# A change to a kernel

A Trainium2 kernel in raw Bass. Each change is traced through the code before it is run; then its result is given, and at the end why.

## The inputs

From the reference program:

~~~python
kernel_name = 'mk_seq_preln_d2_jaxref_r4_5c98be'
~~~

The reference program's inputs, by name, type and shape:

~~~text
L0_attn_x: float32 [8, 1024, 256]
L0_attn_Wq: float32 [256, 256]
L0_attn_Wk: float32 [256, 256]
L0_attn_Wv: float32 [256, 256]
L0_ffn_w_gate: float32 [704, 256]
L0_ffn_w_up: float32 [704, 256]
L0_ffn_w_down: float32 [256, 704]
L1_attn_Wq: float32 [256, 256]
L1_attn_bq: float32 [256]
L1_attn_Wk: float32 [256, 256]
L1_attn_bk: float32 [256]
L1_attn_Wv: float32 [256, 256]
L1_attn_bv: float32 [256]
L1_attn_Wo: float32 [256, 256]
L1_attn_bo: float32 [256]
L1_attn_proj: float32 [64, 16]
L1_attn_W1: float32 [1024, 256]
L1_attn_b1: float32 [1024]
L1_attn_W2: float32 [256, 1024]
L1_attn_b2: float32 [256]
L1_attn_g2: float32 [256]
L1_attn_be2: float32 [256]
L1_attn_g3: float32 [256]
L1_attn_be3: float32 [256]
L1_ffn_ln_gamma: float32 [256]
L1_ffn_ln_beta: float32 [256]
L1_ffn_fc1_q: int32 [256, 1024]
L1_ffn_fc1_scales: float32 [2, 1024]
L1_ffn_fc1_bias: float32 [1024]
L1_ffn_fc2_q: int32 [1024, 256]
L1_ffn_fc2_scales: float32 [8, 256]
L1_ffn_fc2_bias: float32 [256]
~~~

## The kernel

This version passes the check below. Parts that the changes do not touch are left out, as marked.

~~~python
from contextlib import ExitStack
import numpy as np
import concourse.bass as bass
from concourse import mybir
F32 = mybir.dt.float32
F32R = mybir.dt.float32r
I32 = mybir.dt.int32
ALU = mybir.AluOpType
ACT = mybir.ActivationFunctionType
AX = mybir.AxisListType
P = 128
B, S, D = 8, 1024, 256
KD = D // P
TB = S // P
T = B * TB
EPS = 1e-5
BANK = 512
MASKED = -1e30
BLK = 16
FF = 704
# ... lines 21 to 27 left out
class Tally:
    def __init__(self, eng, sem, per=0):
        self.eng, self.sem, self.per, self.base, self.n = eng, sem, per, 0, 0
    def turn(self, i):
# ... lines 32 to 35 left out
    def wait(self):
        self.eng.wait_ge(self.sem, self.base + self.n)
    def close(self):
        assert self.n == self.per, (self.n, self.per)
class Core:
    def __init__(self, nc, ctx):
# ... lines 42 to 44 left out
        self.ident = self.sbuf("ident", [P, P])
# ... lines 46 to 56 left out
        sem = self.sem_scope.enter_context(self.nc.semaphore(name))
# ... lines 58 to 60 left out
        before = self.sem_scope, self.sems
# ... lines 62 to 64 left out
        for sem in self.finished[1]:
# ... lines 66 to 68 left out
class Moments:
    STEPS = 6
    def __init__(self, core, name, n):
# ... lines 72 to 76 left out
        self.steps = n + self.STEPS
# ... lines 78 to 93 left out
class Fp4:
# ... lines 95 to 104 left out
    def scales(self, dve, step, v, slot):
        step.add(dve.tensor_reduce(self.amax[:, :], self.blocked(v), AX.X, ALU.max, apply_absolute_value=True))
# ... lines 107 to 122 left out
class Fp4Weights:
    PIECES = B
# ... lines 125 to 147 left out
    def vector(self, dve, tally, b, stage):
        if stage == 0:
            tally.turn(b)
# ... lines 151 to 154 left out
            dve.sem_inc(self.scaled, 1)
# ... lines 156 to 162 left out
    def divide(self, pool, b):
        pool.wait_ge(self.scaled, b + 1)
        pool.sem_inc(self.core.waited, 1)
        self.fp4.divide(pool, self.piece(b), 0).then_inc(self.divided, 1)
    def restore(self, pool, b):
        pool.wait_ge(self.rounded, b + 1)
        pool.sem_inc(self.core.waited, 1)
        self.fp4.restore(pool, self.piece(b), 0).then_inc(self.quantised, 1)
def split(dve, parts, value, step):
    hi, lo = parts
    step.add(dve.tensor_copy(hi, value))
    step.wait()
    step.add(dve.tensor_tensor(lo, value, hi.bitcast(F32), ALU.subtract))
# ... lines 176 to 179 left out
def part(pair, *index):
    return tuple(a[index] for a in pair)
def tiles_of(dram):
    return dram.rearrange("b s d -> (b s) d").rearrange("(t p) d -> p t d", p=P)
def make_constants(core, pool, made):
    ident = core.ident
    pool.memset(core.minus_half[:, :], -0.5).then_inc(made, 1)
    pool.memset(ident[:, :], 0.0).then_inc(made, 1)
    pool.wait_ge(made, 2)
    pool.affine_select(out=ident[:, :], in_=ident[:, :], compare_op=ALU.not_equal, fill=1.0,
# ... lines 190 to 194 left out
def attention_layer(core, dram, fp4_weights):
    nc = core.nc
    with ExitStack() as ctx:
        outer, core.ctx = core.ctx, ctx
        sbuf, psum, sem = core.sbuf, core.psum, core.sem
        x, ident = core.x, core.ident
        def pair(name, shape):
            return tuple(sbuf(f"a_{name}_{e}", shape, F32R) for e in ("hi", "lo"))
# ... lines 203 to 206 left out
        mask_r, ident_r = sbuf("a_mask_r", [P, P], F32R), sbuf("a_ident_r", [P, P], F32R)
# ... lines 208 to 215 left out
        probs = sbuf("a_probs", [P, 2, S])
        probsT = [pair(f"probsT{s}", [P, S]) for s in range(2)]
        neg_max = sbuf("a_neg_max", [P, TB])
        row_sum = sbuf("a_row_sum", [P, TB])
        inv_sum = sbuf("a_inv_sum", [P, TB])
        ps_score = psum("a_ps_score", [P, 4 * BANK])
        ps_turn = [psum(f"a_ps_turn{s}", [P, BANK]) for s in range(2)]
        ps_out = [psum(f"a_ps_out{s}", [P, BANK]) for s in range(2)]
        core.ctx = outer
        weights_loaded, weights_split = sem("a_weights_loaded"), sem("a_weights_split")
        x0_loaded, x_loaded = sem("a_x0_loaded"), sem("a_x_loaded")
        made, masked = sem("a_constants_made"), sem("a_mask_made")
        ln_step, next_step = sem("a_ln_step"), sem("a_next_step")
        next_var_ready, next_rstd_ready = sem("a_next_var_ready"), sem("a_next_rstd_ready")
        var_ready = sem("a_var_ready")
        rstd_ready = sem("a_rstd_ready")
        xn_ready = sem("a_xn_ready")
        turned = sem("a_turned")
        turned_hi = sem("a_turned_hi")
        turned_lo = sem("a_turned_lo")
        w_score_done, w_score_hi, w_score_lo = sem("a_w_score_done"), sem("a_w_score_hi"), sem("a_w_score_lo")
        proj_done = sem("a_proj_done")
        proj_hi, proj_lo = sem("a_proj_hi"), sem("a_proj_lo")
        score_done = sem("a_score_done")
        max_ready = sem("a_max_ready")
        probs_ready = sem("a_probs_ready")
        out_done = sem("a_out_done")
# ... lines 243 to 272 stand in the diff
                        for e in pieces:
                            front(b + 1, e[0], int(e[1:]))
                def beside(m):
                    if m == 0:
                        tile(b, "fp4", 0)
                    if 1 <= m < 5:
                        tile(b, "moments", m - 1)
                    if m == 4:
                        tile(b, "fp4", 1)
                    if m == 5:
# ... lines 283 to 304 stand in the diff
            def loop(eng):
                for m in range(7):
# ... lines 307 to 312 stand in the diff
                    body(b, False)
                body(B - 1, True)
            return loop
        block = ctx.enter_context(nc.Block())
        @block.sync
        def _(sync):
            load_x(core, sync, dram["x"], range(1), x0_loaded)
            for k, n in enumerate(("a_wq", "a_wk", "a_wvT")):
                sync.dma_start(raw[:, k], dram[n].rearrange("(c p) o -> p c o", p=P)).then_inc(weights_loaded, 16)
            load_x(core, sync, dram["x"], range(1, B), x_loaded)
            fp4_weights.load(sync, dram["f_gate"], dram["f_up"], dram["f_down"])
        @block.gpsimd
        def _(pool):
            make_constants(core, pool, made)
            pool.memset(mask[:, :], 0.0).then_inc(masked, 1)
            pool.wait_ge(masked, 1)
            pool.affine_select(out=mask[:, :], in_=mask[:, :], compare_op=ALU.is_ge, fill=MASKED,
                               base=0, pattern=[[-1, P]], channel_multiplier=1).then_inc(masked, 1)
            fp4_weights.clear(pool)
            def root(b):
                pool.wait_ge(var_ready, b + 1)
                pool.tensor_tensor(rstd[:, :], var_eps[:, :], core.minus_half[:, :], ALU.pow).then_inc(rstd_ready, 1)
                pool.wait_ge(rstd_ready, 2 * b + 1)
                pool.tensor_tensor(shift[:, :], moments.mean[:, :], rstd[:, :], ALU.mult).then_inc(rstd_ready, 1)
            def beside(b):
# ... lines 338 to 340 left out
                pool.sem_inc(core.waited, 1)
# ... lines 342 to 344 left out
                pool.sem_inc(core.waited, 1)
# ... lines 346 to 349 left out
            with pool.Fori(0, B - 1) as b:
                root(b + 1)
                beside(b)
            beside(B - 1)
        @block.vector
        def _(dve):
# ... lines 356 to 358 left out
            def take_moments(b, m):
                if m == 0:
                    step.turn(b)
                    if isinstance(b, int):
                        dve.wait_ge(x0_loaded, 16)
                    else:
                        dve.wait_ge(x_loaded, 16 * (B - 1))
                if m < 2:
                    for j in range(m * TB // 2, (m + 1) * TB // 2):
                        step.add(dve.bn_stats(moments.stats[:, j, :], x[:, bass.ds(b * TB + j, 1), :]))
                else:
                    step.wait()
                    moments.combine(dve, step, var_eps[:, :], EPS, sign=-1).then_inc(var_ready, 1)
                    step.close()
                    if isinstance(b, int):
                        split_weights()
            def split_weights():
                dve.wait_ge(weights_loaded, 48)
                for k, n in enumerate("qkv"):
                    split(dve, part(w[n], slice(None)), raw[:, k], split_tally)
                dve.wait_ge(made, 3)
                split_tally.add(dve.tensor_copy(ident_r[:, :], ident[:, :]))
                dve.wait_ge(masked, 2)
                split_tally.add(dve.tensor_copy(mask_r[:, :], mask[:, :]))
            def tile(b, what, i):
# ... lines 384 to 391 stand in the diff
                        hi, lo = part(probsT[s], slice(None), cols)
                        dve.wait_ge(turned_hi, use + 1)
                        dve.tensor_tensor(lo, ps_turn[probs_use(0, i, k) % 2][:, 0:cols.stop - cols.start],
                                          hi.bitcast(F32), ALU.subtract).then_inc(turned_lo, 1)
                elif what == "fp4":
                    fp4_weights.vector(dve, fp4_tally, b, i)
                elif what == "moments":
                    if i == 0:
                        next_tally.turn(b)
                        dve.wait_ge(x_updated, (b + 1) * TB + 2)
                        dve.sem_inc(core.waited, 1)
                    if i < 4:
                        for j in (2 * i, 2 * i + 1):
                            next_tally.add(dve.bn_stats(next_moments.stats[:, j, :], x[:, bass.ds(b * TB + j, 1), :]))
                    else:
                        next_tally.wait()
                        next_moments.combine(dve, next_tally, next_var_eps[:, :], EPS,
                                             mean=core.mean[:, bass.ds(b * TB, TB)], sign=-1).then_inc(next_var_ready, 1)
                        next_tally.close()
                elif what == "weigh":
                    dve.wait_ge(probs_ready, b * TB + i + 1)
                    dve.reciprocal(inv_sum[:, i:i + 1], row_sum[:, i:i + 1]).then_inc(inv_ready, 1)
                    dve.wait_ge(inv_ready, b * TB + i + 1)
                    dve.wait_ge(out_done, b * TB + i + 1)
                    xt = x[:, b * TB + i, :]
                    dve.scalar_tensor_tensor(xt, ps_out[s][:, 0:D], inv_sum[:, i:i + 1], xt,
                                             ALU.mult, ALU.add).then_inc(x_updated, 1)
            def front(b, what, m):
                if what == "n":
                    if m < 3:
                        take_moments(b, m)
                elif what == "w":
                    for c in range(KD):
                        dve.wait_ge(w_score_hi, c + 1)
                        dve.scalar_tensor_tensor(w_score[1][:, c, :], ps_score[:, c * BANK:c * BANK + D], D ** -0.5,
                                                 w_score[0][:, c, :].bitcast(F32), ALU.mult, ALU.subtract).then_inc(w_score_lo, 1)
                elif what == "t":
                    c, cols = xn_fill(m)
                    dve.wait_ge(turned_hi, xn_use(b, m) + 1)
                    dve.tensor_tensor(xnT[1][:, c, cols], ps_turn[m % 2][:, :], xnT[0][:, c, cols].bitcast(F32),
# ... lines 432 to 449 stand in the diff
                        cols = probs_cols(i, k)
                        act.wait_ge(turned, probs_use(b, i, k) + 1)
                        act.activation(probsT[s][0][:, cols], ps_turn[probs_use(0, i, k) % 2][:, 0:cols.stop - cols.start],
                                       ACT.Copy).then_inc(turned_hi, 1)
                elif what == "fp4" and i == 1:
                    fp4_weights.scalar(act, b)
            def front(b, what, m):
                if what == "n" and m >= 3:
                    act.wait_ge(rstd_ready, 2 * b + 2)
                    for j in range((m - 3) * TB // 4, (m - 2) * TB // 4):
                        act.activation(xn[:, j, :], x[:, b * TB + j, :], ACT.Identity, scale=rstd[:, j:j + 1],
                                       bias=shift[:, j:j + 1]).then_inc(xn_ready, 1)
                elif what == "w":
                    for c in range(KD):
                        act.wait_ge(w_score_done, c + 1)
                        act.activation(w_score[0][:, c, :], ps_score[:, c * BANK:c * BANK + D], ACT.Copy,
                                       scale=D ** -0.5).then_inc(w_score_hi, 1)
                elif what == "t":
                    c, cols = xn_fill(m)
                    act.wait_ge(turned, xn_use(b, m) + 1)
# ... lines 470 to 497 stand in the diff
                    for k in range(banks[i]):
# ... lines 499 to 505 stand in the diff
                    pe.wait_ge(x_updated, b * TB + i + 1)
                    for j in range(i + 1):
                        mm = product(pe, ps_out[s][:, 0:D], part(probsT[s], slice(None), slice(j * P, (j + 1) * P)),
                                     part(v, slice(None), j), start=(j == 0), stop=(j == i))
                    mm.then_inc(out_done, 1)
            def front(b, what, m):
                first = isinstance(b, int)
                if what == "w":
                    pe.wait_ge(weights_split, 8)
                    for c in range(KD):
                        for k in range(KD):
                            mm = product(pe, ps_score[:, c * BANK:c * BANK + D],
                                         part(w["q"], slice(None), k, slice(c * P, (c + 1) * P)),
                                         part(w["k"], slice(None), k), start=(k == 0), stop=(k == KD - 1))
                        mm.then_inc(w_score_done, 1)
                elif what == "t":
                    c, cols = xn_fill(m)
                    pe.wait_ge(xn_ready, b * TB + 4 * (m // 2) + 4)
                    wait_count(pe, turned_lo, xn_use(b, m) - 1)
                    for j in range(4):
                        mm = pe.transpose(ps_turn[m % 2][:, j * P:(j + 1) * P],
                                          xn[:, 4 * (m // 2) + j, c * P:(c + 1) * P], ident[:, :])
                    mm.then_inc(turned, 1)
# ... lines 529 to 555 stand in the diff
        eng.wait_ge(sem, value)
def pipeline(eng, turns, phases, unroll=2, between={}):
    depth = max(lag for lag, _ in phases)
    first = -(-(depth + 2) // unroll) * unroll
    end = turns - (turns - first) % unroll
    def alone(s):
        for lag, run in phases:
            if 0 <= s - lag < turns:
                run(s - lag, (s - lag) % unroll)
    for s in range(first):
        alone(s)
        if s in between:
            between[s]()
    with eng.Fori(0, (end - first) // unroll) as i:
        for k in range(unroll):
            for lag, run in phases:
                run(i * unroll + (first + k - lag), (k - lag) % unroll)
    for s in range(end, turns + depth):
        alone(s)
def fp4_layer(core, dram, weights, performer_raw):
    nc = core.nc
    with ExitStack() as ctx:
        outer, core.ctx = core.ctx, ctx
        sbuf, psum, sem = core.sbuf, core.psum, core.sem
        x, ident = core.x, core.ident
        def pair(name, shape):
            return tuple(sbuf(f"f_{name}_{e}", shape, F32R) for e in ("hi", "lo"))
        gate_w, up_w = pair("gate_w", [P, KD, FF]), pair("up_w", [P, KD, FF])
        down_w = pair("down_w", [P, KF, D])
        with ExitStack() as prep:
            core.ctx = prep
            ps_w = [core.psum(f"f_ps_w{s}", [P, BANK]) for s in range(4)]
# ... lines 588 to 591 left out
            for raw_w, w in ((weights.gate, gate_w), (weights.up, up_w)):
                for c in range(KD):
                    for r0, r1 in ((0, full), (full, KF)):
                        moves = [(raw_w[0:min(P, FF - r * P), r, c * P:(c + 1) * P], (r - r0) * P) for r in range(r0, r1)]
                        c0, c1 = r0 * P, min(FF, r1 * P)
                        fills.append((moves, P, c1 - c0, part(w, slice(None), c, slice(c0, c1))))
            for r in range(KF - 1):
                moves = [(weights.down[:, c, r * P:(r + 1) * P], c * P) for c in range(D // P)]
                fills.append((moves, P, D, part(down_w, slice(None), r)))
            moves = [(weights.down[:, c, FF - P:FF], c * P) for c in range(D // P)]
            fills.append((moves, P, D, part(down_w, slice(None), KF - 1)))
# ... lines 603 to 607 left out
            def _(dve):
                for n, (moves, rows, cols, w) in enumerate(fills):
                    dve.wait_ge(w_hi, n + 1)
                    dve.tensor_tensor(w[1], ps_w[n % 4][0:rows, 0:cols], w[0].bitcast(F32), ALU.subtract).then_inc(w_lo, 1)
# ... lines 612 to 616 left out
            def _(pe):
                pe.wait_ge(weights.quantised, weights.PIECES + 1)
                for n, (moves, rows, cols, w) in enumerate(fills):
                    wait_count(pe, w_lo, n - 3)
                    for src, at in moves:
                        mm = pe.transpose(ps_w[n % 4][0:rows, at:at + src.shape[0]], src,
                                          ident[0:src.shape[0], 0:src.shape[0]])
                    mm.then_inc(w_turned, 1)
            @block.scalar
            def _(act):
                for n, (moves, rows, cols, w) in enumerate(fills):
                    act.wait_ge(w_turned, n + 1)
                    act.activation(w[0], ps_w[n % 4][0:rows, 0:cols], ACT.Copy).then_inc(w_hi, 1)
# ... lines 630 to 640 left out
        ps_gate = psum("f_ps_gate", [P, 2, BANK])
        ps_up = psum("f_ps_up", [P, 2, BANK])
        ps_n = psum("f_ps_n", [P, G * KD * P])
        ps_h = psum("f_ps_h", [P, 2 * BANK])
# ... lines 645 to 679 left out
        def _(dve):
            n_tally, h_tally = Tally(dve, n_step, 4), Tally(dve, h_step, 4)
            n_round, h_round = Tally(dve, n_round_step, 1), Tally(dve, h_round_step, 1)
            def scales_n(t, s):
                n_tally.turn(t)
# ... lines 685 to 688 left out
                dve.sem_inc(n_scaled, 1)
            def round_n(t, s):
                n_round.turn(t)
# ... lines 692 to 702 left out
            def scales_h(t, s):
                h_tally.turn(t)
# ... lines 705 to 708 left out
                dve.sem_inc(h_scaled, 1)
            def round_h(t, s):
                h_round.turn(t)
# ... lines 712 to 770 left out
        def _(pe):
            def turn_n(t, s):
                pe.wait_ge(n_quantised, t + 1)
                wait_count(pe, n_lo, t)
                for j in range(G):
                    for c in range(KD):
                        k = j * KD + c
                        mm = pe.transpose(ps_n[:, k * P:(k + 1) * P],
                                          n_q[s][:, j * D + c * P:j * D + (c + 1) * P], ident[:, :])
                mm.then_inc(n_turned, 1)
            def widen(j, which):
                w, ps, done, read = ((gate_w, ps_gate, gate_done, silu_ready), (up_w, ps_up, up_done, h_ready))[which]
                def phase(t, s):
                    pe.wait_ge(n_lo, t + 1)
                    wait_count(pe, read, G * t + j)
                    for a in range(2):
                        for c in range(KD):
                            k = j * KD + c
                            mm = product(pe, ps[:, a, 0:FH], part(n_T[s], slice(None), slice(k * P, (k + 1) * P)),
                                         part(w, slice(None), c, slice(a * FH, (a + 1) * FH)),
# ... lines 791 to 793 left out
            def turn_h(j):
                def phase(t, s):
                    pe.wait_ge(h_quantised, t + 1)
                    wait_count(pe, h_lo, 2 * (G * t + j))
                    for c in range(KF):
                        at = j * FF + min(c * P, FF - P)
                        mm = pe.transpose(ps_h[:, c * P:(c + 1) * P], h_q[s][:, at:at + P], ident[:, :])
                    mm.then_inc(h_turned, 1)
                return phase
            def narrow(j):
                def phase(t, s):
# ... lines 805 to 808 left out
                    for c in range(KF - 1):
                        product(pe, out, part(h_T[j], slice(None), slice(c * P, (c + 1) * P)), part(down_w, slice(None), c),
# ... lines 811 to 847 left out
def performer_attention(core, dram, attn_dram, raw, mlp_raw):
    nc = core.nc
    outer = core.ctx
    with ExitStack() as ctx:
        core.ctx = ctx
        sbuf, psum = core.sbuf, core.psum
        x, ident, mean, rstd = core.x, core.ident, core.mean, core.rstd
        def pair(name, shape):
            return tuple(sbuf(f"{name}_{e}", shape, F32R) for e in ("hi", "lo"))
# ... lines 857 to 864 left out
        with ExitStack() as prep:
# ... lines 866 to 885 left out
            def _(dve):
# ... lines 887 to 890 left out
                split(dve, part(proj, slice(None)), raw.proj[:, :], step)
# ... lines 892 to 907 left out
        squares = sbuf("p_squares", [P, 2, KD, BANK])
# ... lines 909 to 925 left out
        ps_turn = psum("p_ps_turn", [P, 2 * BANK])
        ps_feat = [psum(f"p_ps_feat{s}", [P, 2 * BANK]) for s in range(2)]
        ps_a = psum("p_ps_a", [P, BANK])
        ps_b = psum("p_ps_b", [P, BANK])
        core.ctx = outer
        sem = core.sem
# ... lines 932 to 937 left out
        proj_done = sem("p_proj_done")
# ... lines 939 to 955 left out
        def _(sync):
            mlp_raw.load_w1(sync, dram)
            for s in range(2):
                sync.sem_inc(attn_stored[s], 1)
            with sync.Fori(0, B) as b:
# ... lines 961 to 964 left out
            for s in range(2):
                sync.wait_ge(attn_stored[s], 16 * B * TB // 4 + 1)
        @block.gpsimd
        def _(pool):
            def tile_of_v(i):
                return v[:, i].rearrange("p h w -> p (h w)")
            with pool.Fori(0, B) as b:
# ... lines 972 to 987 left out
        FRONT = ["t0 t1", "t2 t3 k0", "k1 k2", "k3 v0", "v1 s0 v2", "v3 s1 f0", "f1 f2", "f3 f4", "f5 f6 f7"]
        def front_pieces(slot):
            return [(e[0], int(e[1:])) for e in FRONT[slot].split()]
        def bank_of(fill):
            half, c = fill // 2, fill % 2
            return (ps_feat[half][:, c * BANK:(c + 1) * BANK], slice(half * BANK, (half + 1) * BANK), c)
        def run(tail, merged):
            def loop(eng):
                merged(None, 0)
                with eng.Fori(0, B - 1) as b:
                    tail(b, False)
                    merged(b, b + 1)
                tail(B - 1, True)
                merged(B - 1, None)
            return loop
        @block.vector
        def _(dve):
# ... lines 1005 to 1008 left out
            def statistics(b, tiles):
                if tiles[0] == 0:
                    ln.turn(b)
# ... lines 1012 to 1024 left out
            def split_proj(b, k, fill):
                bank, cols, c = bank_of(fill)
                dve.wait_ge(kq_hi, b * 8 + 4 * k + fill + 1)
                dve.scalar_tensor_tensor(kqT[1][:, c, cols], bank, bias["kq"[k]][:, c:c + 1],
                                         kqT[0][:, c, cols].bitcast(F32), ALU.add, ALU.subtract).then_inc(kq_lo, 1)
            def front(b, what, m):
                if what == "t":
                    half, c = m // 2, m % 2
                    cols = slice(half * BANK, (half + 1) * BANK)
                    dve.wait_ge(nT_hi, b * 4 + m + 1)
                    dve.tensor_tensor(nT[1][:, c, cols], ps_turn[:, c * BANK:(c + 1) * BANK],
                                      nT[0][:, c, cols].bitcast(F32), ALU.subtract).then_inc(nT_lo, 1)
                elif what == "k":
                    split_proj(b, 0, m)
                elif what == "v":
                    dve.wait_ge(proj_done, b * 12 + 4 + m + 1)
# ... lines 1041 to 1048 left out
                elif what == "f":
                    dve.wait_ge(kf_copied, b * TB + m + 1)
                    small_k.add(dve.tensor_reduce(kmax[:, m, :], kf[:, m, :].rearrange("p (h m) -> p h m", h=HEADS),
                                                  AX.X, ALU.max))
# ... lines 1053 to 1063 left out
            def merged(b_out, b_front):
                if b_out is not None:
                    small_o.turn(b_out)
                if b_front is not None:
                    small_k.turn(b_front)
                for i in range(SLOTS):
# ... lines 1070 to 1075 left out
                    if b_front is not None:
                        for what, m in front_pieces(i):
                            front(b_front, what, m)
# ... lines 1079 to 1082 left out
            def tail(b, last):
                small_k.turn(b)
                small_k.n = TB
                small_k.wait()
                small_t.turn(b)
                dve.tensor_reduce(kmax_all[:, :], kmax[:, :, :].rearrange("p t h -> p h t"),
                                  AX.X, ALU.max).then_inc(kmax_ready, 1)
                split_proj(b, 1, 0)
                dve.wait_ge(kmax_turned, b + 1)
                small_t.add(dve.tensor_reduce(stab_col[:, :], ps_b[0:HEADS, 0:P], AX.X, ALU.max))
                small_t.wait()
                dve.tensor_scalar(stab_diag[:, :], ident[0:HEADS, 0:HEADS], stab_col[:, :], None,
# ... lines 1095 to 1106 left out
                for i in range(TB):
# ... lines 1108 to 1110 left out
                    small_t.add(dve.tensor_reduce(q_shift[:, s, :], f, AX.X, ALU.max))
# ... lines 1112 to 1127 left out
                for r in range(2):
                    rows = slice(r * M, (r + 1) * M)
# ... lines 1130 to 1140 left out
        def _(act):
            act.sem_inc(attn_copied, 1)
            def project(b, k, fill):
                bank, cols, c = bank_of(fill)
                act.wait_ge(proj_done, b * 12 + 8 * k + fill + 1)
                act.activation(kqT[0][:, c, cols], bank, ACT.Identity, bias=bias["kq"[k]][:, c:c + 1])
                act.activation(squares[:, fill // 2, c, :], bank, ACT.Square,
                               bias=bias["kq"[k]][:, c:c + 1]).then_inc(kq_hi, 1)
            def front(b, what, m):
                if what == "t":
                    half, c = m // 2, m % 2
                    act.wait_ge(n_turned, b * 4 + m + 1)
                    act.activation(nT[0][:, c, half * BANK:(half + 1) * BANK], ps_turn[:, c * BANK:(c + 1) * BANK],
# ... lines 1154 to 1159 left out
            def merged(b_out, b_front):
                for i in range(SLOTS):
# ... lines 1162 to 1168 left out
                    for what, m in pieces[:1]:
                        front(b_front, what, m)
# ... lines 1171 to 1175 left out
                    for what, m in pieces[1:]:
                        front(b_front, what, m)
# ... lines 1178 to 1192 left out
        def _(pe):
            def project(name, fill):
                bank, cols, c = bank_of(fill)
                for k in range(KD):
                    mm = product(pe, bank, part(w[name], slice(None), k, slice(c * P, (c + 1) * P)),
                                 part(nT, slice(None), k, cols), start=(k == 0), stop=(k == KD - 1))
                mm.then_inc(proj_done, 1)
            def half_squares(b, ps, k, half):
                pe.wait_ge(kq_hi, b * 8 + 4 * k + 2 * half + 2)
                for j in range(4):
                    t = 4 * half + j
                    for c in range(KD):
                        mm = pe.matmul(ps[:, t * HEADS:(t + 1) * HEADS], squares[:, half, c, j * P:(j + 1) * P],
                                       square_sum[:, c, :], start=(c == 0), stop=(c == KD - 1))
                mm.then_inc(halfsq_done, 1)
            def features(i):
                for c in range(KD):
                    mm = product(pe, ps_feat[i % 2][:, c * BANK:(c + 1) * BANK],
                                 part(kqT, slice(None), c, slice(i * P, (i + 1) * P)), part(proj, slice(None)))
                return mm
            def front(b, what, m, b_out, slot):
                if what == "t":
                    half, c = m // 2, m % 2
                    pe.wait_ge(n_ready, b * TB + 4 * half + 4)
# ... lines 1217 to 1220 left out
                    for j in range(4):
                        mm = pe.transpose(ps_turn[:, c * BANK + j * P:c * BANK + (j + 1) * P],
                                          n[:, 4 * half + j, c * P:(c + 1) * P], ident[:, :])
# ... lines 1224 to 1227 left out
                elif what == "v":
                    pe.wait_ge(kq_lo, b * 8 + m + 1)
                    bank = bank_of(m)[0]
                    for u in range(2):
                        t = 2 * m + u
                        for k in range(KD):
                            mm = product(pe, bank[:, u * D:(u + 1) * D], part(nT, slice(None), k, slice(t * P, (t + 1) * P)),
                                         part(w["v"], slice(None), k), start=(k == 0), stop=(k == KD - 1))
                    mm.then_inc(proj_done, 1)
# ... lines 1237 to 1246 left out
            def merged(b_out, b_front):
                if b_out is not None:
                    pe.wait_ge(ctx_copied, 2 * b_out + 2)
                for i in range(SLOTS):
                    pieces = front_pieces(i) if b_front is not None else []
                    j = i - 1
                    if b_out is not None and j >= 0:
                        pe.wait_ge(mixed_ready, b_out * TB + j + 1)
                        pe.wait_ge(attn_copied, b_out * TB + j + 1)
                        for c in range(KD):
                            mm = pe.transpose(ps_b[:, c * P:(c + 1) * P], mixed[j % 2][:, c * P:(c + 1) * P], ident[:, :])
# ... lines 1258 to 1266 left out
                    for what, m in pieces[:1]:
                        front(b_front, what, m, b_out, i)
                    if b_out is not None and j >= 0:
                        pe.wait_ge(mixedT_lo, b_out * TB + j + 1)
                        for c in range(KD):
                            mm = product(pe, ps_b[:, 0:D], part(mixedT[j % 2], slice(None), slice(c * P, (c + 1) * P)),
                                         part(wo, slice(None), c), start=(c == 0), stop=(c == KD - 1))
                        mm.then_inc(attn_done, 1)
                    for what, m in pieces[1:]:
                        front(b_front, what, m, b_out, i)
            def tail(b, last):
# ... lines 1278 to 1282 left out
                pe.transpose(ps_b[0:HEADS, 0:P], kmax_all[:, :], ident[:, :]).then_inc(kmax_turned, 1)
# ... lines 1284 to 1289 left out
                for half in range(2):
                    half_squares(b, ps_a, 1, half)
                for i in range(TB + 2):
# ... lines 1293 to 1298 left out
                    if i >= 2:
# ... lines 1300 to 1302 left out
                        for k in range(PAIRS):
                            mm = pe.transpose(ps_turn[:, k * P:(k + 1) * P], qf[i % 2][:, k * P:(k + 1) * P], ident[:, :])
# ... lines 1305 to 1325 left out
GM = 4
# ... lines 1327 to 1329 left out
class Mlp:
    N, WIDE, Z = 1, 2, 3
    def __init__(self, core, name, func):
        def pair(n, shape):
            return tuple(core.sbuf(f"{name}_{n}_{e}", shape, F32R) for e in ("hi", "lo"))
        self.core, self.name, self.func, self.pair = core, name, func, pair
        self.w1, self.w2 = pair("w1", [P, KD, FM]), pair("w2", [P, FC, D])
        self.b1 = core.sbuf(f"{name}_b1", [P, FC])
        self.scale, self.shift = core.sbuf(f"{name}_scale", [P, KD]), core.sbuf(f"{name}_shift", [P, KD])
    def allocate(self, outer):
        core, name = self.core, self.name
        self.n = [core.sbuf(f"{name}_n{s}", [P, GM, D]) for s in range(2)]
        self.h = core.sbuf(f"{name}_h", [P, KD, BANK])
        self.h2 = [self.pair(f"h{s}", [P, KD, BANK]) for s in range(2)]
        self.a = [core.sbuf(f"{name}_a{s}", [P, BANK]) for s in range(RING)]
        self.a2 = self.pair("a", [P, FC, BANK])
        self.ps_n = core.psum(f"{name}_ps_n", [P, KD * BANK])
        self.ps_wide = [core.psum(f"{name}_ps_wide{s}", [P, BANK]) for s in range(2)]
# ... lines 1348 to 1360 left out
    def wait_z(self, eng, t):
        eng.wait_ge(self.z_added, FC * (t + 1))
    def tensor(self, pe):
        ident = self.core.ident
        def turn_n(t, s):
            pe.wait_ge(self.n_ready, t + 1)
            for c in range(KD):
                wait_count(pe, self.h_ready, KD * (t - 1) + c + 1)
                for j in range(GM):
                    mm = pe.transpose(self.ps_n[:, c * BANK + j * P:c * BANK + (j + 1) * P],
                                      self.n[s][:, j, c * P:(c + 1) * P], ident[:, :])
                mm.then_inc(self.n_turned, 1)
        def widen(f):
            def phase(t, s):
                if f == 0:
                    if isinstance(t, int) and t == 0:
# ... lines 1377 to 1379 left out
                for c in range(KD):
                    mm = product(pe, self.ps_wide[f % 2][:, :], part(self.w1, slice(None), c, slice(f * P, (f + 1) * P)),
                                 part(self.h2[s], slice(None), c), start=(c == 0), stop=(c == KD - 1))
                mm.then_inc(self.wide_done, 1)
            return phase
        def narrow(f):
            def phase(t, s):
                if f == 0:
                    if isinstance(t, int) and t == 0:
# ... lines 1389 to 1391 left out
                for j in range(GM):
                    hi, lo = part(self.a2, slice(None), f, slice(j * P, (j + 1) * P))
                    z = self.ps_z[s][:, j * D:(j + 1) * D]
                    for k, (a, w) in enumerate(((hi, self.w2[0]), (hi, self.w2[1]), (lo, self.w2[0]))):
# ... lines 1396 to 1407 left out
    def scalar(self, act, w1, w2, vectors_ready):
# ... lines 1409 to 1411 left out
        def scale_n(t, s):
            for c in range(KD):
                act.wait_ge(self.n_turned, KD * t + c + 1)
                wait_count(act, self.h_lo, KD * (t - 1) + c + 1)
                act.activation(self.h[:, c, :], self.ps_n[:, c * BANK:(c + 1) * BANK], ACT.Identity,
# ... lines 1417 to 1429 left out
        high_weights(0, w1, self.w1)
        pipeline(act, NM, phases, between={0: vectors_ready, 1: lambda: high_weights(1, w2, self.w2)})
    def low_weights(self, dve, k, w):
        hi, lo = (self.w1, self.w2)[k]
        dve.wait_ge(self.w_hi, k + 1)
        dve.tensor_tensor(lo[:, :, :], w, hi[:, :, :].bitcast(F32), ALU.subtract).then_inc(self.w_lo, 1)
    def split_h(self, dve, first=False):
        def phase(t, s):
            if isinstance(t, int) and t == 0 and not first:
                return
            for c in range(KD):
                hi, lo = part(self.h2[s], slice(None), c)
# ... lines 1442 to 1454 left out
class MlpRaw:
    def __init__(self, raw):
        self.w1 = raw[:, 0:KD * FM].rearrange("p (c o) -> p c o", c=KD)
        self.w2 = raw[:, KD * FM:KD * FM + FC * D].rearrange("p (c o) -> p c o", c=FC)
# ... lines 1459 to 1461 left out
    def load_w1(self, sync, dram):
        sync.dma_start(self.w1[:, :, :], dram["m_w1T"].rearrange("(c p) o -> p c o", p=P)).then_inc(self.w1_loaded, 16)
    def load_q(self, sync, dram):
        for to, of in ((self.w1[:, :, :].bitcast(I32), dram["d_q1"].rearrange("(c p) o -> p c o", p=P)),
                       (self.w2[:, :, :].bitcast(I32), dram["d_q2"].rearrange("(c p) o -> p c o", p=P))):
            sync.dma_start(to, of).then_inc(self.q_loaded, 16)
def performer_mlp(core, dram, attn_dram, raw):
    nc, outer = core.nc, core.ctx
    with ExitStack() as ctx:
# ... lines 1471 to 1485 left out
        sem = core.sem
# ... lines 1487 to 1497 left out
        def _(sync):
            def load_weights():
# ... lines 1500 to 1505 left out
                sync.dma_start(raw.w2[:, :, :], dram["m_w2T"].rearrange("(c p) o -> p c o", p=P)).then_inc(w2_loaded, 16)
# ... lines 1507 to 1538 left out
        def _(dve):
            Y_MADE = GM + 1 + y_moments.steps
            y_tally, o_tally = Tally(dve, y_step, Y_MADE + GM), Tally(dve, o_step, 1 + o_moments.steps + GM)
            def make_y(t, s):
                y_tally.turn(t)
# ... lines 1544 to 1555 left out
            def normalise_y(t, s):
                y_tally.turn(t)
# ... lines 1558 to 1565 left out
                dve.sem_inc(mlp.n_ready, 1)
            def take_z(t, s):
                o_tally.turn(t)
# ... lines 1569 to 1573 left out
                dve.sem_inc(mlp.z_read, 1)
                o_moments.take(dve, o_tally, [o[:, j, :] for j in range(GM)])
                o_moments.combine(dve, o_tally, o_var[:, :], EPS).then_inc(o_var_ready, 1)
            def update_x(t, s):
                o_tally.turn(t)
# ... lines 1579 to 1589 left out
            def split_first_h():
                dve.wait_ge(w2_loaded, 16)
                dve.sem_inc(mlp.w_ready, 1)
# ... lines 1593 to 1595 left out
            def split_w2(t, s):
                if isinstance(t, int) and t == 1:
                    mlp.low_weights(dve, 1, raw.w2[:, :, :])
            dve.wait_ge(raw.w1_loaded, 16)
            dve.sem_inc(mlp.w_ready, 1)
            mlp.low_weights(dve, 0, raw.w1[:, :, :])
# ... lines 1602 to 1608 left out
        def _(act):
            mlp.scalar(act, raw.w1[:, :, :], raw.w2[:, :, :], lambda: act.wait_ge(vectors_loaded, 16 * 8))
# ... lines 1611 to 1614 left out
def dequantised_mlp(core, dram, out_dram, raw):
    nc, outer = core.nc, core.ctx
    with ExitStack() as ctx:
# ... lines 1618 to 1629 left out
        sem = core.sem
# ... lines 1631 to 1661 left out
        def _(dve):
            VARIANCE = moments.steps + 1
            STEPS = VARIANCE + 1 + GM + 2
            tally = Tally(dve, step_done, STEPS)
            def statistics(t, s):
                tally.turn(t)
# ... lines 1668 to 1673 left out
            def normalise(t, s):
                tally.turn(t)
                tally.n = VARIANCE + 1
                if isinstance(t, int) and t == 0:
                    dve.wait_ge(scale1_loaded, 16)
                    dequantise(raw.w1, scale1)
                if isinstance(t, int) and t == 1:
                    dve.wait_ge(scale2_loaded, 16)
                    dequantise(raw.w2, scale2)
# ... lines 1683 to 1688 left out
                dve.sem_inc(mlp.n_ready, 1)
# ... lines 1690 to 1696 left out
            def take_z(t, s):
# ... lines 1698 to 1703 left out
                dve.sem_inc(out_ready, 1)
# ... lines 1705 to 1712 left out
            def split_w2(t, s):
                if isinstance(t, int) and t == 1:
# ... lines 1715 to 1751 left out
def program(nc, d):
    with ExitStack() as ctx:
# ... lines 1754 to 1756 left out
        attn = nc.dram_tensor("attn", [B, S, D], F32).ap()
# ... lines 1758 to 1764 left out
def kernel(**inputs):
# ... lines 1766 to 1772 left out
    dram["out"] = nc.dram_tensor("out", (B, S, D), F32, kind="ExternalOutput").ap()
# ... lines 1774 to 1776 left out
~~~

## The check

Each version is built for the chip and then run in the instruction-level simulator with its race detector on. The run must end, and the outputs must be finite and agree with the reference within bounds. A version can fail by a data race, a semaphore race, a deadlock, NaN or inf, wrong values, a read of memory that it has not written, or a refusal by the build. The simulator fills memory that was never written with NaN and refuses most reads of bytes that still belong to an earlier tile. The race detector takes semaphore waits and drains, with what follows from them, as order. Queue order serves between TensorE's matmuls and transposes, except in the row-tile case below; on another engine it does not order a compute instruction's write after an earlier compute instruction's read, whatever the distance. It also counts as data races, when nothing orders them, two engines on one PSUM bank and 32-partition quadrant, reads included; two matmuls from different row tiles of one tiling mode into one bank and quadrant; and two Pool instructions in which different Q7 cores both read or both write the same 16 partitions, the cores being counted from each operand's start partition. A wait on an engine's compute instruction covers its earlier compute instructions. Most reads of SBUF or PSUM bytes last written under another tensor's name are refused, padding included.

## Change 1, to the kernel above

~~~diff
--- before.py
+++ after.py
@@ -243,30 +243,41 @@
         inv_ready = sem("a_inv_ready")
         x_updated = sem("a_x_updated")
         banks = [(i + 1 + 3) // 4 for i in range(TB)]
-        FILLS = 8
         USES = sum(banks) + 4
+        LAST = banks[TB - 1]
+        FILLS = [("q", 0), ("q", 1), ("v", 0), ("v", 1), ("q", 2), ("q", 3), ("v", 2), ("v", 3)]
         def probs_use(b, i, k):
-            return 4 + b * USES + sum(banks[:i]) + k
+            return (b + 1) * USES + 2 + k if i == TB - 1 else b * USES + 4 + LAST + sum(banks[:i]) + k
         def xn_use(b, m):
-            return b * USES + m
+            return b * USES + (m if m < 2 else m + LAST)
+        def first_bank(i):
+            return i if banks[i] == 1 else 2 * (i % 2)
+        def probs_at(i):
+            return slice(BANK * (i // 2 % 2) if banks[i] == 1 else 0, None)
         def xn_fill(m):
             return m % 2, slice((m // 2) * BANK, (m // 2 + 1) * BANK)
         def proj_fill(m):
             bank = ps_score[:, (m % 4) * BANK:(m % 4 + 1) * BANK]
-            if m < 4:
-                c, half = m % 2, m // 2
+            what, n = FILLS[m]
+            if what == "q":
+                c, half = n % 2, n // 2
                 return bank, part(qT, slice(None), c, slice(half * BANK, (half + 1) * BANK))
-            return bank, tuple(e[:, 2 * (m - 4):2 * (m - 4) + 2, :].rearrange("p t d -> p (t d)") for e in v)
+            return bank, tuple(e[:, 2 * n:2 * n + 2, :].rearrange("p t d -> p (t d)") for e in v)
         def probs_cols(i, k):
             return slice(k * BANK, min((i + 1) * P, (k + 1) * BANK))
-        MOMENTS = ["", "", "", "n0", "n1", "n2", "n3 n4", "n5 n6"]
-        def schedule(tile, front):
+        AHEAD = ["", "", "n0", "n1", "n2", "n3 n4", "n5 n6", ""]
+        TILES = ["", "", "s2 t0", "s3 w0 t1", "s4 w1 t2", "s5 w2 t3 w3 t4", "s6 w4 t5", "s7 t6 w5"]
+        STEPS = {"s": "scores", "t": "turn", "w": "weigh"}
+        def skip_uses(eng, sem):
+            eng.wait_ge(sem, 2)
+            eng.sem_inc(sem, LAST)
+        def schedule(tile, front, skip_turn):
             def projections(b, beside):
-                for m in range(FILLS):
+                for m in range(len(FILLS)):
                     front(b, "p", m)
-                    if m == 6:
-                        tile(b, "scores", 0)
                     beside(m)
+                tile(b, "scores", 0)
+                tile(b, "scores", 1)
             def body(b, last):
                 def ahead(*pieces):
                     if not last:
@@ -283,22 +294,17 @@
                         tile(b, "moments", 4)
                     if m == 7:
                         tile(b, "fp4", 2)
-                for i in range(1, TB):
-                    tile(b, "scores", i)
-                    if i == TB - 1:
-                        tile(b, "turn", i - 1)
-                    if i >= 2:
-                        tile(b, "weigh", i - 2)
-                    if i < TB - 1:
-                        tile(b, "turn", i - 1)
-                    ahead(*MOMENTS[i].split())
+                for i in range(2, TB):
+                    for e in TILES[i].split():
+                        tile(b, STEPS[e[0]], int(e[1:]))
+                    ahead(*AHEAD[i].split())
+                ahead("t0", "t1")
                 tile(b, "turn", TB - 1)
                 tile(b, "weigh", TB - 2)
-                ahead("t0", "t1")
+                ahead("t2", "t3")
                 tile(b, "weigh", TB - 1)
-                ahead("t2", "t3")
                 if last:
-                    for m in range(FILLS):
+                    for m in range(len(FILLS)):
                         beside(m)
                 else:
                     projections(b + 1, beside)
@@ -307,6 +313,8 @@
                     front(0, "n", m)
                 front(0, "w", 0)
                 for m in range(4):
+                    if m == 2:
+                        skip_turn(eng)
                     front(0, "t", m)
                 projections(0, lambda m: None)
                 with eng.Fori(0, B - 1) as b:
@@ -384,8 +392,8 @@
                 s = i % 2
                 if what == "scores":
                     dve.wait_ge(score_done, b * TB + i + 1)
-                    dve.tensor_reduce(neg_max[:, i:i + 1], ps_score[:, 2 * s * BANK:2 * s * BANK + (i + 1) * P],
-                                      AX.X, ALU.max, negate=True).then_inc(max_ready, 1)
+                    at = first_bank(i) * BANK
+                    dve.tensor_reduce(neg_max[:, i:i + 1], ps_score[:, at:at + (i + 1) * P], AX.X, ALU.max, negate=True).then_inc(max_ready, 1)
                 elif what == "turn":
                     for k in range(banks[i]):
                         use, cols = probs_use(b, i, k), probs_cols(i, k)
@@ -432,18 +440,21 @@
                                       ALU.subtract).then_inc(turned_lo, 1)
                 else:
                     bank, (hi, lo) = proj_fill(m)
-                    dve.wait_ge(proj_hi, b * FILLS + m + 1)
+                    dve.wait_ge(proj_hi, b * len(FILLS) + m + 1)
                     dve.tensor_tensor(lo, bank, hi.bitcast(F32), ALU.subtract).then_inc(proj_lo, 1)
             dve.sem_inc(x_updated, 2)
             dve.sem_inc(fp4_weights.quantised, 1)
-            schedule(tile, front)(dve)
+            schedule(tile, front, lambda eng: skip_uses(eng, turned_lo))(dve)
         @block.scalar
         def _(act):
             def tile(b, what, i):
                 s = i % 2
                 if what == "scores":
                     act.wait_ge(max_ready, b * TB + i + 1)
-                    act.activation(probs[:, s, 0:(i + 1) * P], ps_score[:, 2 * s * BANK:2 * s * BANK + (i + 1) * P],
+                    if i in (4, 5):
+                        act.wait_ge(turned, probs_use(b, i - 2, 0) + 1)
+                    at = first_bank(i) * BANK
+                    act.activation(probs[:, s, probs_at(i)][:, 0:(i + 1) * P], ps_score[:, at:at + (i + 1) * P],
                                    ACT.Exp, bias=neg_max[:, i:i + 1], accum_out=row_sum[:, i:i + 1]).then_inc(probs_ready, 1)
                 elif what == "turn":
                     for k in range(banks[i]):
@@ -470,28 +481,28 @@
                     act.activation(xnT[0][:, c, cols], ps_turn[m % 2][:, :], ACT.Copy).then_inc(turned_hi, 1)
                 elif what == "p":
                     bank, (hi, lo) = proj_fill(m)
-                    act.wait_ge(proj_done, b * FILLS + m + 1)
+                    act.wait_ge(proj_done, b * len(FILLS) + m + 1)
                     act.activation(hi, bank, ACT.Copy).then_inc(proj_hi, 1)
-            schedule(tile, front)(act)
+            schedule(tile, front, lambda eng: skip_uses(eng, turned_hi))(act)
         @block.tensor
         def _(pe):
             def tile(b, what, i):
                 s = i % 2
                 if what == "scores":
-                    if i >= 2:
-                        pe.wait_ge(probs_ready, b * TB + i - 1)
+                    at = first_bank(i) * BANK
+                    if i < 4:
+                        pe.wait_ge(proj_lo, b * len(FILLS) + 5 + i)
                     else:
-                        pe.wait_ge(proj_lo, b * FILLS + 6 + 2 * i)
+                        pe.wait_ge(probs_ready, b * TB + max(2 * (i - 3), i - 1))
                     for k in range(banks[i]):
                         cols = probs_cols(i, k)
-                        out = ps_score[:, 2 * s * BANK + cols.start:2 * s * BANK + cols.stop]
+                        out = ps_score[:, at + cols.start:at + cols.stop]
                         last_bank = k == banks[i] - 1
                         for c in range(KD):
                             mm = product(pe, out, part(qT, slice(None), c, slice(i * P, (i + 1) * P)),
                                          part(xnT, slice(None), c, cols), start=(c == 0), stop=(c == KD - 1 and not last_bank))
                         if last_bank:
-                            at = 2 * s * BANK + i * P
-                            mm = pe.matmul(ps_score[:, at:at + P], ident_r[:, :], mask_r[:, :], start=False, stop=True)
+                            mm = pe.matmul(ps_score[:, at + i * P:at + (i + 1) * P], ident_r[:, :], mask_r[:, :], start=False, stop=True)
                     mm.then_inc(score_done, 1)
                 elif what == "turn":
                     pe.wait_ge(probs_ready, b * TB + i + 1)
@@ -499,7 +510,7 @@
                         pe.wait_ge(turned_lo, probs_use(b, i, k) - 1)
                         for j in range(4 * k, min(i + 1, 4 * k + 4)):
                             mm = pe.transpose(ps_turn[probs_use(0, i, k) % 2][:, (j % 4) * P:(j % 4 + 1) * P],
-                                              probs[:, s, j * P:(j + 1) * P], ident[:, :])
+                                              probs[:, s, probs_at(i)][:, j * P:(j + 1) * P], ident[:, :])
                         mm.then_inc(turned, 1)
                 elif what == "weigh":
                     pe.wait_ge(turned_lo, probs_use(b, i, banks[i] - 1) + 1)
@@ -529,27 +540,28 @@
                 elif what == "p":
                     if first and m == 0:
                         pe.wait_ge(w_score_lo, KD)
-                    if m in (0, 2):
-                        pe.wait_ge(turned_lo, xn_use(b, m + 1) + 1)
+                    if m in (0, 4):
+                        pe.wait_ge(turned_lo, xn_use(b, 1 + m // 2) + 1)
                     if m >= 4:
-                        pe.wait_ge(proj_lo, b * FILLS + m - 3)
+                        pe.wait_ge(proj_lo, b * len(FILLS) + m - 3)
                     elif not first:
                         pe.wait_ge(probs_ready, b * TB - 1 + m // 2)
                     bank = proj_fill(m)[0]
-                    if m < 4:
-                        c, half = m % 2, m // 2
+                    what, n = FILLS[m]
+                    if what == "q":
+                        c, half = n % 2, n // 2
                         for k in range(KD):
                             mm = product(pe, bank, part(w_score, slice(None), k, slice(c * P, (c + 1) * P)),
                                          part(xnT, slice(None), k, slice(half * BANK, (half + 1) * BANK)),
                                          start=(k == 0), stop=(k == KD - 1))
                     else:
                         for u in range(2):
-                            t = 2 * (m - 4) + u
+                            t = 2 * n + u
                             for k in range(KD):
                                 mm = product(pe, bank[:, u * D:(u + 1) * D], part(xnT, slice(None), k, slice(t * P, (t + 1) * P)),
                                              part(w["v"], slice(None), k), start=(k == 0), stop=(k == KD - 1))
                     mm.then_inc(proj_done, 1)
-            schedule(tile, front)(pe)
+            schedule(tile, front, lambda eng: skip_uses(eng, turned))(pe)
         core.ctx = outer
 def wait_count(eng, sem, value):
     if not (isinstance(value, int) and value <= 0):
~~~

### Trace

1. The hunks in order.
 - Helper hunk: `FILLS` becomes a list of 8, `LAST` is new, `probs_use` and `xn_use` are renumbered, `first_bank` and `probs_at` are new, `proj_fill` is reordered, and `MOMENTS` gives way to `AHEAD` and `TILES`. It adds `skip_uses`, and scores 0 and 1 now follow the projections.
 - Body hunk: tile order comes from `TILES`, and `t0 t1` precede turn 7.
 - Loop hunk: `skip_turn(eng)` runs before m == 2.
 - DVE: the reduction reads from `first_bank(i)`; `skip_uses` acts on `turned_lo`.
 - ACT: the exponential uses new banks and probs columns, with an extra `turned` wait for i 4 and 5; `skip_uses` acts on `turned_hi`.
 - PE: scores get new banks and waits, turns read `probs_at` columns, projections change order and waits, and `skip_uses` acts on `turned`.

2. Constants. TB = 8, so `banks` = [1,1,1,1,2,2,2,2], its sum is 12, USES = 16 and LAST = 2. For b = 0, `xn_use` gives 0, 1, 4, 5. `probs_use` gives 6, 7, 8, 9 for i = 0..3, then 10-11, 12-13, 14-15 for i = 4, 5, 6, and 18-19 for i = 7. Next, t0 and t1 of b = 1 are uses 16 and 17, and t2 and t3 are 20 and 21. The body runs t0, t1, turn 7, t2, t3, so a middle block is contiguous. Bank parity also holds: use 4 goes to `ps_turn[0]`, and so does use 18.

3. Is the skip safe? In the prologue each engine does `eng.wait_ge(sem, 2)` and then adds 2 to the semaphore it produces itself. The count goes 2 to 4, and t2 then makes 5, which is `xn_use(0, 2) + 1`. PE's t2 waits for `turned_lo` 3, met only after both low halves of t0 and t1 plus DVE's skip. The producer has waited for its own earlier increments, so the order is fixed. This closes.

4. Projections. Fills 0 to 7 use banks 0..3 twice. Fills 0..3 (q0, q1, v0, v1) read xnT columns 0..511, guarded by `turned_lo` at `xn_use(b, 1) + 1`. Fill 4 waits for `xn_use(b, 3) + 1` before the other half. Fills m >= 4 wait for `proj_lo` at m - 3 (plus 8b), the low half of fill m - 4 in that bank. Scores i < 4 wait for `proj_lo` at 5 + i, the second fill of bank i. Scores 3 has thus seen all eight fills, so later reads of qT and v are covered. This closes.

5. Does scores 4 overwrite live probs? Probs 2 sits at columns 512..895 of slot 0, and probs 4 covers 0..639. ACT adds `act.wait_ge(turned, probs_use(b, i - 2, 0) + 1)`, so turn 2 has been read first. Could that wait hang? PE's order is s4, w1, t2. w1 needs the low half of turn 1, which ACT and DVE issue before their s4 pieces. t2 then needs probs 2 and `turned_lo` 7, both already on the way. PE reaches t2 without ACT's s4. For i = 5, PE issues s5, w2, t3, and w2 needs turn 2. ACT does t2 right after s4, so this closes also.

6. PE's wait before scores 4 to 7 is `pe.wait_ge(probs_ready, b * TB + max(2 * (i - 3), i - 1))`. By hand at b = 0:
 - i = 4: max(2, 3) = 3. Banks 0 and 1 were last read by exponentials 0 and 1, which a count of 2 covers.
 - i = 5: max(4, 4) = 4, which covers exponentials 2 and 3.
 - i = 6: max(6, 5) = 6, which covers exponentials 4 and 5. Exponential 5 waits for turn 3, which PE issued before s6, so it arrives.
 - i = 7: max(8, 6) = 8.

7. Can `probs_ready` be 8 before scores 7? The printed producer is ACT's exponential, `.then_inc(probs_ready, 1)`, once per tile. Exponentials 0 to 6 bring it to 7. The eighth is tile 7's own, behind `act.wait_ge(max_ready, b * TB + i + 1)`, or 8. DVE's eighth reduction waits for `score_done` 8, and PE posts that only after s7's matmuls, which stand behind the wait. So PE, DVE and ACT form a cycle.

8. Is there an initial credit that offsets it? DVE's printed extras are `dve.sem_inc(x_updated, 2)` and the `quantised` increment; neither is on `probs_ready`. ACT's printed body from `def _(act):` goes straight to `def tile` and adds no credit. The other waits agree with an unbiased count: turn i waits for `b * TB + i + 1`, and the next block's first projections wait for `b * TB - 1 + m // 2`, that is 7 and then 8 at b = 1. The cycle stands at b = 0, in the first trip of the `Fori`, whatever the timing.

9. Turn 7 in the last block. Uses run 0 to 117 through t3 of b = 7, and turns 0 to 6 take 118 to 127, leaving `turned_lo` at 128. `ahead("t0", "t1")` does nothing when `last` is true, so uses 128 and 129 are never made, and no skip is printed there. Turn 7 is use 130, and PE waits for `turned_lo` 129. That is a second hang, met only if the first were absent.

10. Could a race come before b = 0 scores 7? The probsT slots: PE issues w0 before t2, w1 before t3, w2 before t4, w3 before t5, and w4 before t6. ACT writes each only after that turn's `turned`. The Trainium skill states that matmuls start and complete in program order, so the earlier weigh has finished reading. On the score banks, DVE's reduction, ACT's exponential and the next PE write are chained by `score_done`, `max_ready` and `probs_ready`. Probs 3 at 512 in slot 1 does not touch probs 1 at 0..255. Probs 6 overwrites slot 0 after ACT has waited for turn 4's copies. No race shows in the printed lines.

11. Operand legality: scores 6 ends at column 896 from bank 0, inside two banks, and `probs_at` slices stay within 1024 columns. The reduction still crosses banks only as a read. No buffers grow.

12. Weighing: the self-wait of scores 7 is certain on every schedule and is met in the first attention block. The missing skip in the last block is a later fault of the same kind. Nothing earlier was found to raise a race or a bad read. The forecast is a hang.

Verdict before the run: it deadlocks (chance of passing: 3 in 100).

### Result

The version deadlocked.

~~~text
DeadlockException: Deadlock detected!
simulate(): machine quiescent with 34 timeline(s) still parked — deadlock:
  core 0 I-106: parked on SemWait { wait: SyncWait { sync_type: semaphore, id: 104, ant_name: Some("f_w_scaled"), wait_mode: sem_ge_reg, wait_value: None, wait_reg: Some("Pool_tmp_97") }, receive_overhead_ns: 8 }
  core 0 I-1329: parked on SemWait { wait: SyncWait { sync_type: semaphore, id: 133, ant_name: Some("a_probs_ready"), wait_mode: sem_ge_reg, wait_value: None, wait_reg: Some("PE_tmp_1165") }, receive_overhead_ns: 29 }
  core 0 I-1860: parked on SemWait { wait: SyncWait { sync_type: semaphore, id: 97, ant_name: Some("barrier_Pool_Activation_PE_DVE_SP_release"), wait_mode: sem_ge_imm, wait_value: Some(1), wait_reg: None }, receive_overhead_ns: 0 }
  core 0 I-438: parked on SemWait { wait
~~~

## Trying a fix

Steps 6 to 8 found this: I-1329 is parked on "a_probs_ready" through "PE_tmp_1165", fitting the count of 8 before scores 7; the message is cut. The repair needs bank readers' counts 2, 4, 5, 6 and a final skip of uses 128 and 129, after count 128.

~~~diff
--- before.py
+++ after.py
@@ -269,6 +269,6 @@
         TILES = ["", "", "s2 t0", "s3 w0 t1", "s4 w1 t2", "s5 w2 t3 w3 t4", "s6 w4 t5", "s7 t6 w5"]
         STEPS = {"s": "scores", "t": "turn", "w": "weigh"}
-        def skip_uses(eng, sem):
-            eng.wait_ge(sem, 2)
+        def skip_uses(eng, sem, made):
+            eng.wait_ge(sem, made)
             eng.sem_inc(sem, LAST)
         def schedule(tile, front, skip_turn):
@@ -300,4 +300,6 @@
                     ahead(*AHEAD[i].split())
                 ahead("t0", "t1")
+                if last:
+                    skip_turn(B * USES)
                 tile(b, "turn", TB - 1)
                 tile(b, "weigh", TB - 2)
@@ -315,5 +317,5 @@
                 for m in range(4):
                     if m == 2:
-                        skip_turn(eng)
+                        skip_turn(2)
                     front(0, "t", m)
                 projections(0, lambda m: None)
@@ -445,5 +447,5 @@
             dve.sem_inc(x_updated, 2)
             dve.sem_inc(fp4_weights.quantised, 1)
-            schedule(tile, front, lambda eng: skip_uses(eng, turned_lo))(dve)
+            schedule(tile, front, lambda made: skip_uses(dve, turned_lo, made))(dve)
         @block.scalar
         def _(act):
@@ -484,5 +486,5 @@
                     act.wait_ge(proj_done, b * len(FILLS) + m + 1)
                     act.activation(hi, bank, ACT.Copy).then_inc(proj_hi, 1)
-            schedule(tile, front, lambda eng: skip_uses(eng, turned_hi))(act)
+            schedule(tile, front, lambda made: skip_uses(act, turned_hi, made))(act)
         @block.tensor
         def _(pe):
@@ -494,5 +496,5 @@
                         pe.wait_ge(proj_lo, b * len(FILLS) + 5 + i)
                     else:
-                        pe.wait_ge(probs_ready, b * TB + max(2 * (i - 3), i - 1))
+                        pe.wait_ge(probs_ready, b * TB + min(2 * (i - 3), i - 1))
                     for k in range(banks[i]):
                         cols = probs_cols(i, k)
@@ -562,5 +564,5 @@
                                              part(w["v"], slice(None), k), start=(k == 0), stop=(k == KD - 1))
                     mm.then_inc(proj_done, 1)
-            schedule(tile, front, lambda eng: skip_uses(eng, turned))(pe)
+            schedule(tile, front, lambda made: skip_uses(pe, turned, made))(pe)
         core.ctx = outer
 def wait_count(eng, sem, value):
~~~

Scores 4 to 7 now wait for exactly the exponentials that last read their banks, so none waits for itself. In the last block each producer waits for 128 of its own increments, adds 2, and turn 7 finds 129 and 130; the last count is 132. The new risk is a semaphore race at the skips or one in left-out lines that the hang hid. The recounted orders of turns, weighs and probs slots close, so a pass is likely. Chance of passing: 87 in 100.

The patched version passed the check.

The run confirms the bank counts and the final skip together; neither was run alone, nor on a chip. The patch cures both waits and keeps the change. It gives up some overlap: for one, in the last block, turn 7's first fill also waits for the low half of use 127, although use 126 was the last in its bank. The word "needs" before the patch is too strong. For the skip, numbering the last block's turn 7 from 128 would also remove the gap. For the counts, only tile 7's wait had to drop: by step 6 the old 3 and 6 of tiles 4 and 6 can be met, and tile 5's 4 did not change.

## Why change 1 failed

The deciding rule comes from the code: a wait is met only by increments that do not depend on it. Before the change, scores i >= 2 waited for b * TB + i - 1, at most six exponentials of the block for tile 7, and the uses of `ps_turn` were numbered without a gap. A chip would hang too; the Trainium skill's page on debugging hangs names unsatisfiable semaphore waits as a usual cause.

The trace in hindsight. The forecast was right. Step 7 decided it, with step 6's arithmetic, and step 8 excludes a credit from the printed bodies.

The first result settles that the wait on `probs_ready` hangs. It does not test step 9, because the run stopped first. By the code step 9 holds: `turned_lo` reaches 7 * 16 + 6 + 10 = 128 in the last block, while turn 7 waits for 129. A version with that fault alone was not run. The patched version does not have it: the skip before turn 7 brings the count to 130, and its waits for 129 and 130 are met.

To carry over. When a change renumbers semaphore thresholds, evaluate each wait for every tile and check that the needed increments do not depend on the waiting instruction. Recount the last iteration separately when it omits pieces that the numbering assumes.
